# A change to a kernel

A Trainium2 kernel in raw Bass. Each change is traced through the code before it is run; then its result is given, and at the end why.

## The inputs

From the reference program:

~~~python
kernel_name = 'mk_vit_tower_cls_d1_tok_img1024_r4_1e375f'
~~~

The reference program's inputs, by name, type and shape:

~~~text
x: float32 [8, 512, 256, 4]
cls_tok: float32 [1, 1, 256]
L0_tok_weight: float32 [256, 4]
L0_tok_weighted_sum: float32 [256, 256]
L0_attn_w_qkv: float32 [768, 256]
L0_attn_b_qkv: float32 [768]
L0_attn_w_out: float32 [256, 256]
L0_attn_b_out: float32 [256]
L0_ffn_W_router: float32 [256, 8]
L0_ffn_W_gate: float32 [8, 256, 512]
L0_ffn_b_gate: float32 [8, 512]
L0_ffn_W_up: float32 [8, 256, 512]
L0_ffn_b_up: float32 [8, 512]
L0_ffn_W_out: float32 [8, 512, 256]
L0_ffn_b_out: float32 [8, 256]
~~~

## The kernel

This version passes the check below. Parts that the changes do not touch are left out, as marked.

~~~python
import concourse.bass as bass
from concourse import mybir
from contextlib import ExitStack
F32 = mybir.dt.float32
F16 = mybir.dt.float16
BF16 = mybir.dt.bfloat16
I32 = mybir.dt.int32
U32 = mybir.dt.uint32
ALU = mybir.AluOpType
ACT = mybir.ActivationFunctionType
AX = mybir.AxisListType
B, S, C, D1 = 8, 512, 256, 4
NH, HD = 16, 16
E, M, TOPK = 8, 512, 2
P = 128
KC = C // P
XC = C * D1 // P
MC = M // P
GU = KC * 2 * M
TPB = S // P
NT = B * TPB + 1
NTOK = B * (S + 1)
# ... lines 23 to 25 left out
TR = RT * P
REG = NTOK + TR
NJ = (NTOK * TOPK + E * (TR - 1)) // TR
NR = NTOK // TR + 1
ROW = C + 2
# ... lines 31 to 38 left out
T_IOTA, T_BASE, T_TARGET, T_FAR = 0, E, 2 * E, 2 * E + TPB * TOPK
T_COLS = T_FAR + 1
# ... lines 41 to 51 left out
def wait(eng, sem, value):
    if not isinstance(value, int) or value > 0:
        eng.wait_ge(sem, value)
def apart(eng):
    eng.nop(nofuse=True)
class Chain:
    def __init__(self, eng, sem, per):
        self.eng, self.sem, self.per = eng, sem, per
# ... lines 60 to 66 left out
def is_cls(ts, ring=RING):
    return isinstance(ts[0], int) and ts[0] * ring + ts[1] == NT - 1
def rows_of(ts, ring=RING):
    return B if is_cls(ts, ring) else P
def at_tile(ts):
    return ts[0] * TRING + ts[1], ts[1], rows_of(ts, TRING)
def split_bias(dve, done, rows, parts, rest, one_hot):
# ... lines 74 to 79 left out
    for i in range(3):
        link(dve.tensor_copy(parts[:, i, :], rows if i == 0 else rest))
        if i < 2:
            link(dve.tensor_tensor(rest, rows if i == 0 else rest, parts[:, i, :], ALU.subtract))
    link(dve.tensor_scalar(parts[:, 0, :], parts[:, 0, :], one_hot[:, 0:1], None, ALU.mult))
    for i in (1, 2):
        link(dve.scalar_tensor_tensor(parts[:, 0, :], parts[:, i, :], one_hot[:, i:i + 1], parts[:, 0, :], ALU.mult, ALU.add))
def rows_at(ap, start, n):
    return ap[start:start + n, :] if isinstance(start, int) else ap[bass.ds(start, n), :]
def of_tile(t, n, r):
    return t[0:r, n, :] if isinstance(n, int) else t[0:r, bass.ds(n, 1), :].rearrange("p a c -> p (a c)")
def dyn_row(ap, n):
    if isinstance(n, int):
        return ap[n]
    return ap[bass.ds(n, 1)].rearrange("a p n -> (a p) n")
def vit_block(nc, x_t, cls, tok_w, tok_ws, w_qkv, b_qkv, w_o, b_o, w_router, w_gu, b_gate, b_up,
              w_down, b_down, ident, upper, table, steps, out):
    with ExitStack() as ctx:
        ctx.enter_context(nc.allow_low_precision("fp16 halves of fp32 values; masks of zeros and ones"))
        def sb(name, shape, dt=F32):
            return ctx.enter_context(nc.sbuf_tensor(name, shape, dt))
        routed = nc.dram_tensor("routed", [E * REG + TR, ROW], F32, kind="Internal").ap()
        expert_out = nc.dram_tensor("expert_out", [OUT_ROWS, C], F32, kind="Internal").ap()
# ... lines 103 to 128 stand in the diff
        def sem(name):
            return ctx.enter_context(nc.semaphore(name))
        xs = sb("xs", [P, 2, XC * P])
# ... lines 132 to 138 stand in the diff
        mv = sb("mv", [P, 2, 2])
        rstd = sb("rstd", [P, 2, 3])
        z1 = sb("z1", [P, 2, C])
        z1t = sb("z1t", [P, 2, KC, P])
# ... lines 143 to 149 left out
        tokws = prod[:, D1 * C:(D1 + KC) * C].rearrange("p (k c) -> p k c", k=KC)
        bias_rest = pq[0:3, 0, :, :].rearrange("p d a -> p (d a)")[:, 0:3 * C]
        bias_parts = sb("bias_parts", [3, 3, 3 * C], BF16)
        logits = sb("logits", [P, RING, NH * NH])
        lmax = sb("lmax", [P, NH])
        prob = sb("prob", [P, 2, NH * NH])
# ... lines 156 to 162 stand in the diff
        stats_done, eps_added, root_done, rstd_done = (sem(n) for n in ("stats_done", "eps_added", "root_done", "rstd_done"))
        z1_done, z1t_done, z1t_copied = sem("z1_done"), sem("z1t_done"), sem("z1t_copied")
        qkv_done, qkv_copied = sem("qkv_done"), sem("qkv_copied")
        pq_done, pq_summed, l_copied, logits_summed = (sem(n) for n in ("pq_done", "pq_summed", "l_copied", "logits_summed"))
# ... lines 167 to 172 left out
        N_CONSTS = 16 * 3
# ... lines 174 to 177 left out
        def _(sp):
            def load(dst, src, s):
                sp.dma_start(dst, src).then_inc(s, 16)
            load(tokw[:, :, :], tok_w.unsqueeze(0).broadcast_to([P, D1, C]), first_consts)
            load(tokws[:, :, :], tok_ws, first_consts)
            for t in range(2):
                load(xs[:, t, :], x_t[t], x_loaded[t])
            load(h[0:B, NT - 1, :], cls.broadcast_to([B, C]), cls_loaded)
            load(id32[:, :], ident, consts)
# ... lines 187 to 192 stand in the diff
                        wait(sp, h_done, n - 1)
                        load(xs[:, s % 2, :], dyn_row(x_t, n), x_loaded[s % 2])
                if ts := at(8):
                    n, s, r = at_tile(ts)
                    if is_cls(ts, TRING):
                        dst = att_dram[:, :, 0, :]
                    else:
                        b = ts[0] * (TRING // TPB) + s // TPB
                        dst = att_dram[b] if isinstance(b, int) else att_dram[bass.ds(b, 1)].rearrange("b h n d -> (b h) n d")
                        dst = dst[:, 1:, :].rearrange("h (p t) d -> p t h d", t=TPB)[:, s % TPB, :, :]
# ... lines 203 to 208 stand in the diff
        @block.gpsimd
        def _(pool):
            pool.memset(half[:, :], -0.5).then_inc(filled, 1)
            pool.memset(ones16[:, :], 1.0).then_inc(filled, 1)
            pool.wait_ge(filled, 1)
            def values(ts, first, heads, dst, done):
# ... lines 215 to 218 left out
                pool.tensor_tensor(dst, p_.unsqueeze(2).broadcast_to(shape), v_.unsqueeze(1).broadcast_to(shape), ALU.mult).then_inc(done, 1)
            def keys(ts, first, heads, dst, done):
# ... lines 221 to 224 left out
                pool.tensor_tensor(dst, q_.unsqueeze(2).broadcast_to(shape), k_.unsqueeze(1).broadcast_to(shape), ALU.mult).then_inc(done, 1)
            def step(at, u, m):
# ... lines 227 to 240 left out
                if ts := at(0):
# ... lines 242 to 244 left out
                    apart(pool)
                    pool.tensor_scalar(rstd[0:r, s % 2, 0:1], mv[0:r, s % 2, 1:2], EPS, None, ALU.add).then_inc(eps_added, 1)
                    pool.wait_ge(eps_added, n + 1)
                    pool.tensor_tensor(rstd[0:r, s % 2, 1:2], rstd[0:r, s % 2, 0:1], half[0:r, :], ALU.pow).then_inc(root_done, 1)
                    pool.wait_ge(root_done, n + 1)
                    apart(pool)
                    pool.tensor_scalar(rstd[0:r, s % 2, 2:3], mv[0:r, s % 2, 0:1], rstd[0:r, s % 2, 1:2], -1.0, ALU.mult, ALU.mult).then_inc(rstd_done, 1)
            pool.wait_ge(bias_split, 8)
            run(pool, step)
        @block.scalar
        def _(act):
            def copy(done, dst, src):
                act.activation(dst, src, ACT.Copy).then_inc(done, 1)
            def step(at, u, m):
                if ts := at(1):
# ... lines 260 to 262 left out
                    apart(act)
                    act.activation(z1[0:r, s % 2, :], of_tile(h, n, r), ACT.Identity, scale=rstd[0:r, s % 2, 1:2],
                                   bias=rstd[0:r, s % 2, 2:3]).then_inc(z1_done, 1)
# ... lines 266 to 269 left out
                if ts := at(5):
# ... lines 271 to 274 left out
                    act.activation(prob[0:r, s % 2, :], logits[0:r, s % RING, :], ACT.Exp, scale=SCALE).then_inc(prob_done, 1)
# ... lines 276 to 282 left out
                if ts := at(1):
# ... lines 284 to 286 left out
                    copy(z1t_copied, z1t[:, s % 2, :, 0:r], Z1T_BANK[:, 0:KC * P].rearrange("p (k t) -> p k t", k=KC)[:, :, 0:r])
                if (ts := at(-1)) and not is_cls(ts, TRING):
                    n, s, r = at_tile(ts)
                    act.wait_ge(h_done, n + 1)
                    apart(act)
                    copy(h_copied, of_tile(h, n, P), H_BANK[:, 0:C])
            run(act, step)
        @block.tensor
        def _(pe):
            def summed(bank, products, r, done):
                for i in range(HD):
                    last = pe.matmul(bank[0:r, 0:PE_HEADS * NH], id32[0:r, 0:r], products[:, i, :], start=i == 0, stop=i == HD - 1)
                last.then_inc(done, 1)
            def step(at, u, m):
# ... lines 301 to 310 left out
                if ts := at(2):
                    n, s, r = at_tile(ts)
                    if isinstance(n, int) and n == 0:
                        pe.wait_ge(filled, 2)
                        pe.wait_ge(bias_split, 8)
                    pe.wait_ge(z1t_copied, n + 1)
                    wait(pe, qkv_copied, n)
                    for bank, lo, hi in ((QK_BANK, 0, 2 * C), (V_BANK, 2 * C, 3 * C)):
                        pe.matmul(bank[0:r, 0:hi - lo], ones16[:, 0:r], bias_parts[:, 0, lo:hi], start=True, stop=False)
                        for c in range(KC):
                            last = pe.matmul(bank[0:r, 0:hi - lo], z1t[:, s % 2, c, 0:r], wqkv[:, c, lo:hi],
                                             start=False, stop=c == KC - 1)
                    last.then_inc(qkv_done, 1)
                if ts := at(1):
                    n, s, r = at_tile(ts)
                    if isinstance(n, int) and n == 0:
                        pe.wait_ge(consts, N_CONSTS)
                    pe.wait_ge(z1_done, n + 1)
                    wait(pe, z1t_copied, n)
                    for c in range(KC):
                        last = pe.transpose(Z1T_BANK[:, c * P:c * P + r], z1[0:r, s % 2, c * P:(c + 1) * P], id32[0:r, 0:r])
# ... lines 332 to 343 left out
        def _(dve):
            chain = {n: Chain(dve, links[n], per) for n, per in dict(stats=1, qk=1, max=1, sum=2).items()}
            dve.wait_ge(first_consts, 32)
            for d in range(D1):
                for c in range(KC):
                    dve.tensor_tensor(wtok[:, d * KC + c, :], tokws[:, c, :], tokw[:, d, :], ALU.mult).then_inc(wtok_ready, 1)
            dve.wait_ge(wtok_ready, XC)
            dve.wait_ge(consts, N_CONSTS)
            split_bias(dve, bias_split, bqkv[:, :], bias_parts, bias_rest, id32[0:3, 0:3])
            def shift(ts):
                n, s, r = at_tile(ts)
                dve.wait_ge(l_copied, n + 1)
                dve.wait_ge(logits_summed, n + 1)
                dve.wait_ge(mq_summed, n + 1)
                lg = logits[0:r, s % RING, :].rearrange("p (h g) -> p h g", h=NH)
                chain["max"].start(n)
                chain["max"].link(dve.tensor_reduce(lmax[0:r, :], lg, AX.X, ALU.max))
                dve.tensor_tensor(lg, lg, lmax[0:r, :].unsqueeze(2).broadcast_to([r, NH, NH]), ALU.subtract).then_inc(logits_done, 1)
# ... lines 362 to 367 stand in the diff
                k_ = qkv[0:r, s, C:2 * C].rearrange("p (g d) -> p g d", g=NH)
                dve.tensor_tensor(
                    prod[0:r, :].rearrange("p (h g d) -> p h g d", h=DVE_HEADS, g=NH),
                    q_.unsqueeze(2).broadcast_to([r, DVE_HEADS, NH, HD]),
                    k_.unsqueeze(1).broadcast_to([r, DVE_HEADS, NH, HD]), ALU.mult).then_inc(links["qk"], 1)
            def scale_result(ts):
# ... lines 374 to 380 left out
                dve.tensor_tensor(mine, mine, inv[:, 0:SUM_HEADS].unsqueeze(2).broadcast_to([r, SUM_HEADS, HD]), ALU.mult)
                dve.tensor_tensor(theirs, A_BANK[s % 2][0:r, 0:PE_HEADS * HD].rearrange("p (h d) -> p h d", h=PE_HEADS),
                                  inv[:, SUM_HEADS:].unsqueeze(2).broadcast_to([r, PE_HEADS, HD]), ALU.mult).then_inc(att_done, 1)
            def mixed_sum(ts, products, dst, done, summed):
                n, s, r = at_tile(ts)
                dve.wait_ge(done, n + 1)
                dve.tensor_reduce(dst[0:r, DVE_HEADS * NH:SUM_HEADS * NH], products[0:r, s % 2, :].rearrange("p (a d) -> p a d", d=HD),
                                  AX.X, ALU.add).then_inc(summed, 1)
            def qk_sum(ts):
                n, s, r = at_tile(ts)
                wait(dve, prob_done, n - 3)
                dve.wait_ge(links["qk"], n + 1)
                dve.tensor_reduce(logits[0:r, s % RING, 0:DVE_HEADS * NH], prod[0:r, :].rearrange("p (a d) -> p a d", d=HD),
                                  AX.X, ALU.add).then_inc(logits_summed, 1)
            def stats_of(ts):
# ... lines 396 to 401 left out
                apart(dve)
                chain["stats"].start(n)
                chain["stats"].link(dve.bn_stats(stats[0:r, s % 2, :], of_tile(h, n, r)))
                apart(dve)
                dve.bn_aggr(mv[0:r, s % 2, :], stats[0:r, s % 2, :]).then_inc(stats_done, 1)
            def attend(ts, before):
                n, s, r = at_tile(ts)
                dve.wait_ge(prob_done, n + 1)
                if before:
                    dve.wait_ge(logits_summed, at_tile(before)[0] + 1)
# ... lines 412 to 415 left out
                dve.tensor_tensor(
                    prod[0:r, :].rearrange("p (h d g) -> p h d g", h=DVE_HEADS, d=HD),
                    p_[:, 0:DVE_HEADS, :].unsqueeze(2).broadcast_to([r, DVE_HEADS, HD, NH]),
                    v_.unsqueeze(1).broadcast_to([r, DVE_HEADS, HD, NH]), ALU.mult).then_inc(prod_done, 1)
# ... lines 420 to 427 left out
            def step(at, u, m):
                if ts := at(5):
# ... lines 430 to 452 stand in the diff
        def sb(name, shape, dt=F32):
# ... lines 454 to 472 stand in the diff
        att = sb("att_rows", [P, TRING, C])
# ... lines 474 to 480 stand in the diff
        rl = sb("rl", [P, TPB, E])
        top = sb("top", [P, TPB, E])
# ... lines 483 to 496 left out
        target = sb("target", [P, TPB, TOPK])
        gmax = sb("gmax", [P, 5])
# ... lines 499 to 509 stand in the diff
        mask_done, rank_done, slot_done, rank_read = sem("mask_done"), sem("rank_done"), sem("slot_done"), sem("rank_read")
# ... lines 511 to 519 stand in the diff
        def preparing(u, m):
            if u % TPB:
                return None
            e = m * 2 + (3 + u // TPB)
            return None if isinstance(e, int) and not 0 <= e < E else e
        def at_group(ts):
            q, s = ts
            if is_cls(ts, TRING):
                return q * 2 + s // TPB, s // TPB, s, 1, B
            if s % TPB == TPB - 1:
                return q * 2 + s // TPB, s // TPB, s - (TPB - 1), TPB, P
# ... lines 531 to 546 stand in the diff
                    n, s, r = at_tile(ts)
                    q = ts[0]
                    wait(sp, attt_done, n + 1 - TRING)
                    apart(sp)
                    if is_cls(ts, TRING):
                        src = att_dram.rearrange("b h n d -> b (h n d)")[:, 0:C]
                    else:
# ... lines 554 to 563 stand in the diff
            run(sp, step)
            sp.wait_ge(pads_filled, RT + 1)
            sp.dma_start(routed[E * REG:, :].rearrange("(p t) r -> p t r", t=RT), pad_rows[:, :, :]).then_inc(padded, 16)
            sp.wait_ge(pad_at_done, 1)
            for e in range(E):
# ... lines 569 to 582 stand in the diff
            pool.tensor_copy(id16[:, :], id32[:, :]).then_inc(cast, 1)
            def weight_max(e):
                pool.wait_ge(gmax_done, e + 1)
                apart(pool)
                pool.partition_all_reduce(gmax[:, 1:2], gmax[:, 0:1], P, bass.bass_isa.ReduceOp.max).then_inc(gmax_all, 1)
            def inverse_root(ts):
                n, s, r = at_tile(ts)
                pool.wait_ge(stats2_done, n + 1)
                wait(pool, z2_done, n - 1)
# ... lines 592 to 598 stand in the diff
                    group = ts[0] * 2 + s // TPB + 1
                    pool.wait_ge(rows_copied, n + 1)
                    pool.wait_ge(weights_done, group)
                    pool.wait_ge(slot_done, group)
                    apart(pool)
                    for k in range(TOPK):
                        pool.indirect_dma_start(
                            out=routed[:, :],
# ... lines 607 to 616 left out
        def _(act):
            def copy(done, dst, src):
                act.activation(dst, src, ACT.Copy).then_inc(done, 1)
            def split_high(e):
                act.wait_ge(scale_done, e + 1)
                dst = gu_hi[:, e * GU:(e + 1) * GU] if isinstance(e, int) else gu_hi[:, bass.ds(e * GU, GU)]
                act.activation(dst, gu_in[:, :], ACT.Copy, scale=gmax[:, 4:5]).then_inc(gu_hi_done, 1)
            def step(at, u, m):
                if ts := at(3):
                    n, s, r = at_tile(ts)
                    act.wait_ge(z2_done, n + 1)
                    wait(act, scattered[s], 16 * TOPK * ts[0])
                    act.activation(zx[0:r, s, 0, 0:C].bitcast(F16)[:, 0:C], z2[0:r, s % 2, :], ACT.Copy, scale=ZS).then_inc(high_done, 1)
# ... lines 630 to 635 left out
                if ts := at(3):
                    n, s, r = at_tile(ts)
                    act.wait_ge(z2t_done, n + 1)
                    wait(act, rl_done, n - 1)
                    copy(z2t_copied, z2t[:, s % 2, :, 0:r], Z2T_BANK[:, 0:KC * P].rearrange("p (k t) -> p k t", k=KC)[:, :, 0:r])
                if ts := at(4):
                    n, s, r = at_tile(ts)
                    act.wait_ge(low_done, n + 1)
                    act.activation(zx[0:r, s, 1, 0:C].bitcast(F16), zx[0:r, s, 0, 0:C].bitcast(F16), ACT.Copy).then_inc(rows_copied, 1)
                if ts := at(0):
                    n, s, r = at_tile(ts)
# ... lines 647 to 652 stand in the diff
        @block.tensor
        def _(pe):
            def transpose(bank, src, r):
                for c in range(KC):
                    last = pe.transpose(bank[:, c * P:c * P + r], src[0:r, c * P:(c + 1) * P], id32[0:r, 0:r])
                return last
# ... lines 659 to 664 stand in the diff
                    for c in range(KC):
                        last = pe.matmul(Y_BANK[0:r, 0:C], attt[:, s % 2, c, 0:r], wo[:, c, :], start=False, stop=c == KC - 1)
                    last.then_inc(y_done, 1)
                if ts := at(3):
                    n, s, r = at_tile(ts)
                    pe.wait_ge(z2_done, n + 1)
                    wait(pe, z2t_copied, n)
                    transpose(Z2T_BANK, z2[:, s % 2, :], r).then_inc(z2t_done, 1)
# ... lines 673 to 682 left out
                if ts := at(4):
# ... lines 684 to 687 left out
                    for c in range(KC):
                        last = pe.matmul(RL_BANK[s // TPB][0:r, (s % TPB) * E:(s % TPB + 1) * E], z2t[:, s % 2, c, 0:r], wr[:, c, :],
                                         start=c == 0, stop=c == KC - 1)
                    last.then_inc(rl_done, 1)
                if ts := at(0):
                    n, s, r = at_tile(ts)
# ... lines 694 to 709 stand in the diff
            def weight_size(e):
                dve.wait_ge(gu_loaded, 16 * (e + 1))
                dve.tensor_reduce(gmax[:, 0:1], gu_in[:, :], AX.X, ALU.max, apply_absolute_value=True).then_inc(gmax_done, 1)
            def weight_scale(e):
                c = chain["scale"]
# ... lines 715 to 719 left out
                c.link(dve.tensor_scalar(gmax[:, 4:5], gmax[:, 3:4], WS, None, ALU.mult))
                inv = inv_scale[:, e:e + 1] if isinstance(e, int) else inv_scale[:, bass.ds(e, 1)]
                b = bu[:, e * MC:(e + 1) * MC] if isinstance(e, int) else bu[:, bass.ds(e * MC, MC)]
                dve.tensor_scalar(inv, gmax[:, 2:3], 1.0 / (WS * ZS), None, ALU.mult)
                dve.tensor_scalar(b, b, gmax[:, 4:5], ZS, ALU.mult, ALU.mult).then_inc(scale_done, 1)
            def split_low(e):
                dve.wait_ge(gu_hi_done, e + 1)
                lo, hi = ((t[:, e * GU:(e + 1) * GU] if isinstance(e, int) else t[:, bass.ds(e * GU, GU)]) for t in (gu_lo, gu_hi))
                dve.scalar_tensor_tensor(lo, gu_in[:, :], gmax[:, 4:5], hi, ALU.mult, ALU.subtract).then_inc(gu_split, 1)
            def residual(ts):
                n, s, r = at_tile(ts)
                dve.wait_ge(y_done, n + 1)
                row = of_tile(h, n, r)
                dve.tensor_tensor(row, Y_BANK[0:r, 0:C], row, ALU.add).then_inc(h2_done, 1)
                dve.wait_ge(h2_done, n + 1)
                apart(dve)
                chain["stats2"].start(n)
# ... lines 737 to 749 stand in the diff
                halves = zx[0:r, s, 0, 0:C].bitcast(F16)
                dve.scalar_tensor_tensor(halves[:, C:], z2[0:r, s % 2, :], ZS, halves[:, 0:C], ALU.mult, ALU.subtract).then_inc(low_done, 1)
            def route(g, odd_, s0, tiles, r, n):
# ... lines 753 to 757 left out
                apart(dve)
# ... lines 759 to 761 left out
                apart(dve)
# ... lines 763 to 766 left out
                dve.tensor_tensor(below[0:r, 0:tiles, :], top[0:r, 0:tiles, :], top[0:r, 0:tiles, 0:1].broadcast_to([r, tiles, E]),
                                  ALU.subtract).then_inc(below_done, 1)
# ... lines 769 to 772 left out
                c.link(dve.tensor_tensor(mask[0:r, odd_, 0:tiles, :, :],
                                         tab[0:r, T_IOTA:T_IOTA + E].unsqueeze(1).unsqueeze(1).broadcast_to(every),
                                         top_f[0:r, 0:tiles, :].unsqueeze(3).broadcast_to(every), ALU.is_equal))
                wait(dve, rank_done, g)
                dve.tensor_tensor(mask16[0:r, 0:tiles, :], mask[0:r, odd_, 0:tiles, 0, :], mask[0:r, odd_, 0:tiles, 1, :], ALU.add).then_inc(mask_done, 1)
            def weights_of(g, odd_, s0, tiles, r):
# ... lines 779 to 785 left out
                c.link(dve.tensor_tensor(pk[0:r, 0:tiles, :], ex[0:r, odd_, 0:tiles, 0:TOPK],
                                         total[0:r, 1, 0:tiles].unsqueeze(2).broadcast_to(both), ALU.mult))
# ... lines 788 to 790 left out
                dve.tensor_tensor(zx[0:r, places, :, C], pk[0:r, 0:tiles, :], den[0:r, 1, 0:tiles].unsqueeze(2).broadcast_to(both),
                                  ALU.mult).then_inc(weights_done, 1)
                dve.tensor_scalar(target[:, :, :], target[:, :, :], float(TOPK * TPB * P), None, ALU.add)
            def slots_of(g, odd_, s0, tiles, r):
# ... lines 795 to 797 left out
                c.link(dve.tensor_tensor(ranks[0:r, 0:tiles, :], R_BANK[0:r, 0:tiles * E].rearrange("p (t e) -> p t e", t=tiles),
                                         count[0:r, :].unsqueeze(1).broadcast_to([r, tiles, E]), ALU.add))
                c.link(dve.tensor_tensor(ranked[0:r, 0:tiles, :, :], mask[0:r, odd_, 0:tiles, :, :],
                                         ranks[0:r, 0:tiles, :].unsqueeze(2).broadcast_to([r, tiles, TOPK, E]), ALU.mult))
# ... lines 802 to 804 left out
            def step(at, u, m):
# ... lines 806 to 808 left out
                    residual(ts)
                if (ts := at(6)) and (of := at_group(ts)):
                    weights_of(*of)
# ... lines 812 to 819 stand in the diff
                    weight_scale(e)
                if (e := preparing((u - 2) % TRING, m)) is not None and u >= 2:
                    split_low(e)
            run(dve, step)
            c = chain["table"]
            c.start(0)
            dve.wait_ge(rank_read, NT // TPB + 1)
            dve.tensor_copy(pad_at[:, :], count[0:1, :]).then_inc(pad_at_done, 1)
            rows_, tiles_, end_, begin_, start_ = (n_f[:, i, :] for i in range(5))
            c.link(dve.tensor_tensor(rows_, count[0:1, :], tab[0:1, T_BASE:T_BASE + E], ALU.subtract))
            c.link(dve.tensor_tensor(tiles_cmp[:, :, :], rows_.unsqueeze(2).broadcast_to([1, E, NR]),
                                     steps_in[:, NJ:].unsqueeze(1).broadcast_to([1, E, NR]), ALU.is_gt))
            c.link(dve.tensor_reduce(tiles_, tiles_cmp[:, :, :], AX.X, ALU.add))
            c.link(dve.tensor_tensor_scan(end_, tiles_, tiles_, 0.0, ALU.add, ALU.bypass))
            c.link(dve.tensor_tensor(begin_, end_, tiles_, ALU.subtract))
            c.link(dve.scalar_tensor_tensor(start_, begin_, -float(TR), tab[0:1, T_BASE:T_BASE + E], ALU.mult, ALU.add))
            j_ = steps_in[:, 0:NJ]
            j_b = j_.unsqueeze(2).broadcast_to([1, NJ, E])
            past, reached, mine = (sel[:, i, :, :] for i in range(3))
            c.link(dve.tensor_tensor(past, j_b, end_.unsqueeze(1).broadcast_to([1, NJ, E]), ALU.is_ge))
            c.link(dve.tensor_tensor(reached, j_b, begin_.unsqueeze(1).broadcast_to([1, NJ, E]), ALU.is_ge))
            c.link(dve.tensor_tensor(mine, reached, past, ALU.subtract))
            c.link(dve.tensor_tensor(mine, mine, start_.unsqueeze(1).broadcast_to([1, NJ, E]), ALU.mult))
# ... lines 843 to 845 left out
            c.link(dve.scalar_tensor_tensor(row_, j_, float(TR), tmp_, ALU.mult, ALU.add))
            c.link(dve.tensor_scalar(used_, expert_, float(E), None, ALU.is_lt))
            c.link(dve.tensor_scalar(row_, row_, -float(E * REG), None, ALU.add))
            c.link(dve.tensor_tensor(row_, row_, used_, ALU.mult))
            c.link(dve.tensor_scalar(step_tab[:, NJ:], row_, float(E * REG), None, ALU.add))
            c.link(dve.tensor_scalar(step_tab[:, 0:NJ], expert_, float(E - 1), None, ALU.min))
def expert_stage(nc, kept, routed, expert_out):
    gu_hi, gu_lo, down, bg, bu, bd = (kept[n] for n in ("gu_hi", "gu_lo", "down", "bg", "bu", "bd"))
    inv_scale, id16, step_tab, banks = (kept[n] for n in ("inv_scale", "id16", "step_tab", "banks"))
    GU_BANK, ZT_BANK, Y_BANK = banks[0:4], banks[4:6], banks[6:8]
    with ExitStack() as ctx:
        def sb(name, shape, dt=F32):
            return ctx.enter_context(nc.sbuf_tensor(name, shape, dt))
        def sem(name):
            return ctx.enter_context(nc.semaphore(name))
        zg = sb("zg", [P, RING, RT, ROW])
        zt = sb("zt", [P, 2, 2 * KC, TR], F16)
        sg = sb("sg", [P, MC, TR])
        hid = sb("hid", [P, 2, MC, TR])
# ... lines 865 to 871 left out
        def expert(eng, n):
            return eng.value_load(step_tab[0:1, n:n + 1] if isinstance(n, int) else step_tab[0:1, bass.ds(n, 1)],
                                  min_val=0, max_val=E - 1)
        def run(eng, step):
            pipeline(eng, NJ, 2, 1, 6, step)
        @block.sync
        def _(sp):
            def step(at, u, m):
                if ts := at(-2):
                    q, s = ts
                    n = q * RING + s
                    wait(sp, stored[s % 2], 16 * RT * (2 * q + s // 2 - 1))
                    i = NJ + n
                    row = sp.value_load(step_tab[0:1, i:i + 1] if isinstance(i, int) else step_tab[0:1, bass.ds(i, 1)],
                                        min_val=0, max_val=E * REG)
                    sp.dma_start(zg[:, s, :, :], routed[bass.ds(row, TR), :].rearrange("(p t) r -> p t r", t=RT)).then_inc(loaded[s], 16)
            run(sp, step)
        @block.gpsimd
        def _(pool):
            def step(at, u, m):
                if ts := at(1):
                    q, s = ts
                    n = q * RING + s
                    for t in range(RT):
                        pool.wait_ge(yw_done, n * RT + t + 1)
                        apart(pool)
# ... lines 898 to 902 left out
            pool.wait_ge(stored[0], 16 * RT * (NJ // 2))
            pool.wait_ge(stored[1], 16 * RT * (NJ // 2))
        @block.scalar
        def _(act):
            def step(at, u, m):
# ... lines 908 to 911 left out
                for c in range(MC):
                    if at(0):
                        act.wait_ge(gu_done, n * MC + c + 1)
                        wait(act, hid_done, n * MC + c + 1 - MC)
                        act.activation(sg[:, c, :], GU_BANK[c][:, 0:TR], ACT.Silu,
                                       scale=inv_scale[:, bass.ds(e, 1)], bias=bg[:, bass.ds(e * MC + c, 1)]).then_inc(silu_done, 1)
                    if c == 0 and (ts := at(1)):
                        q1, s1 = ts
                        wait(act, stored[s1 % 2], 16 * RT * (2 * q1 + s1 // 2))
                        for t in range(RT):
                            act.wait_ge(ye_done, (q1 * RING + s1) * RT + t + 1)
                            act.activation(yw[:, s1 % 2, t, :], ye[:, s1 % 2, t, :], ACT.Copy, scale=zg[:, s1, t, C:C + 1]).then_inc(yw_done, 1)
                if ts := at(-1):
# ... lines 925 to 927 left out
                    wait(act, gu_done, (n - 1) * MC)
# ... lines 929 to 931 left out
        def _(dve):
            def step(at, u, m):
                if ts := at(1):
# ... lines 935 to 937 left out
                    for t in range(RT):
                        dve.wait_ge(y_done, n * RT + t + 1)
                        wait(dve, yw_done, (n - 2) * RT + t + 1)
                        dve.scalar_tensor_tensor(ye[:, s % 2, t, :], Y_BANK[t][:, 0:C], inv_scale[:, bass.ds(e, 1)],
                                                 bd[:, bass.ds(e * C, C)], ALU.mult, ALU.add).then_inc(ye_done, 1)
                if ts := at(0):
# ... lines 944 to 947 left out
                    for c in range(MC):
                        dve.wait_ge(silu_done, n * MC + c + 1)
                        dve.scalar_tensor_tensor(hid[:, s % 2, c, :], GU_BANK[c][:, TR:2 * TR], bu[:, bass.ds(e * MC + c, 1)],
                                                 sg[:, c, :], ALU.add, ALU.mult).then_inc(hid_done, 1)
            run(dve, step)
        @block.tensor
        def _(pe):
            def step(at, u, m):
# ... lines 956 to 959 left out
                def gate_up(c):
                    wait(pe, hid_done, n * MC + c + 1 - MC)
                    for half_ in range(2):
                        dst = GU_BANK[c][:, half_ * TR:(half_ + 1) * TR]
                        for k in range(KC):
                            at_ = e * GU + (k * 2 * M + half_ * M + c * P)
                            hi, lo = gu_hi[:, bass.ds(at_, P)], gu_lo[:, bass.ds(at_, P)]
                            z_hi, z_lo = zt[:, s % 2, k, :], zt[:, s % 2, KC + k, :]
                            pe.matmul(dst, hi, z_hi, start=k == 0, stop=False)
                            pe.matmul(dst, hi, z_lo, start=False, stop=False)
                            last = pe.matmul(dst, lo, z_hi, start=False, stop=k == KC - 1)
                    last.then_inc(gu_done, 1)
                def project(c):
                    pe.wait_ge(hid_done, n * MC + c + 1)
                    for t in range(RT):
                        if c == 0:
                            wait(pe, ye_done, (n - 1) * RT + t + 1)
                        last = pe.matmul(Y_BANK[t][:, 0:C], hid[:, s % 2, c, t * P:(t + 1) * P],
                                         down[:, bass.ds(e * (MC * C) + c * C, C)], start=c == 0, stop=c == MC - 1)
                        if c == MC - 1:
                            last.then_inc(y_done, 1)
                if at(0):
                    pe.wait_ge(zt_copied, n + 1)
                    for c in range(MC):
# ... lines 984 to 986 left out
                if ts := at(-1):
# ... lines 988 to 991 left out
                    for t in range(RT):
                        halves = zg[:, s1, t, 0:C].bitcast(F16)
                        for c in range(2 * KC):
                            last = pe.transpose(bank[:, c * TR + t * P:c * TR + (t + 1) * P], halves[:, c * P:(c + 1) * P], id16[:, :])
                    last.then_inc(zt_done, 1)
                if at(0):
                    project(MC - 2)
                    project(MC - 1)
            run(pe, step)
def dyn_batch(ap, n):
    if isinstance(n, int):
        return ap[n]
    return ap[bass.ds(n, 1)].rearrange("a p t n -> (a p) t n")
def combine_stage(nc, expert_out, h, out):
    SP_ = S // P
    with ExitStack() as ctx:
        def sb(name, shape, dt=F32):
            return ctx.enter_context(nc.sbuf_tensor(name, shape, dt))
        def sem(name):
            return ctx.enter_context(nc.semaphore(name))
# ... lines 1012 to 1021 left out
        def _(sp):
            sp.dma_start(cls_eo[:, :, :], expert_out[TOPK * B * S:, :].rearrange("(b k) c -> b k c", k=TOPK)).then_inc(cls_in, 16)
            def load(m):
                for s in range(2):
                    wait(sp, summed, m * 2 + s - 1)
                    sp.dma_start(eo[:, s, :, :, :].rearrange("p t k c -> p t (k c)"), dyn_batch(eo_v, m * 2 + s)).then_inc(in_loaded[s], 16)
            load(0)
            with sp.Fori(1, B // 2) as m:
                load(m)
        @block.vector
        def _(dve):
# ... lines 1033 to 1036 left out
            def add(m):
                for s in range(2):
# ... lines 1039 to 1043 left out
                    tiles = h[:, b:b + SP_, :] if isinstance(b, int) else h[:, bass.ds(b, SP_), :]
# ... lines 1045 to 1049 left out
        def _(act):
            act.wait_ge(cls_sum, 2)
            act.dma_start(out[:, 0, :], cls_eo[:, 1, :]).then_inc(cls_out, 16)
            with act.Fori(0, B // 2) as m:
                for s in range(2):
                    act.wait_ge(summed, m * 2 + s + 1)
                    dst = out[bass.ds(m * 2 + s, 1), 1:, :].rearrange("b (p s) c -> (b p) (s c)", s=SP_)
                    act.dma_start(dst, oo[:, s, :, :].rearrange("p s c -> p (s c)")).then_inc(out_stored[s], 16)
# ... lines 1058 to 1060 left out
def kernel(x, cls_tok, L0_tok_weight, L0_tok_weighted_sum, L0_attn_w_qkv, L0_attn_b_qkv, L0_attn_w_out, L0_attn_b_out,
# ... lines 1062 to 1067 left out
    a = {k: np.asarray(v) for k, v in dict(
        x=x, cls=cls_tok, tw=L0_tok_weight, tws=L0_tok_weighted_sum, wqkv=L0_attn_w_qkv, bqkv=L0_attn_b_qkv,
        wo=L0_attn_w_out, bo=L0_attn_b_out, wr=L0_ffn_W_router, wg=L0_ffn_W_gate, bg=L0_ffn_b_gate, wu=L0_ffn_W_up,
        bu=L0_ffn_b_up, wd=L0_ffn_W_out, bd=L0_ffn_b_out).items()}
    perm = np.concatenate([np.arange(2 * C), 2 * C + np.arange(C).reshape(NH, HD).T.ravel()])
    gu = np.stack([a["wg"], a["wu"]], 2).reshape(E, KC, P, 2 * M).transpose(0, 2, 1, 3).reshape(E, P, GU)
    table = np.zeros((P, T_COLS), np.float32)
# ... lines 1075 to 1078 left out
    arrays = dict(
        x_t=a["x"].reshape(B, P, TPB, KC, P, D1).transpose(0, 2, 4, 5, 3, 1).reshape(NT - 1, P, XC * P),
        cls=a["cls"].reshape(1, C),
        tok_w=a["tw"].T,
        tok_ws=chunked(a["tws"].T),
        w_qkv=chunked(a["wqkv"][perm].T),
        b_qkv=a["bqkv"][perm].reshape(1, 3 * C),
        w_o=chunked(a["wo"].T),
        b_o=a["bo"].reshape(1, C),
        w_router=chunked(a["wr"]),
        w_gu=gu,
        b_gate=a["bg"].reshape(E, MC, P).transpose(2, 0, 1).reshape(P, E * MC),
        b_up=a["bu"].reshape(E, MC, P).transpose(2, 0, 1).reshape(P, E * MC),
        w_down=a["wd"].reshape(E, MC, P, C).transpose(2, 0, 1, 3).reshape(P, E * MC * C),
        b_down=a["bd"].reshape(1, E * C),
        ident=np.eye(P, dtype=np.float32),
        upper=np.triu(np.ones((P, P), np.float32), 1),
        table=table,
        steps=np.concatenate([np.arange(NJ), TR * np.arange(NR)]).astype(np.float32).reshape(1, -1),
# ... lines 1098 to 1106 left out
~~~

## The check

Each version is built for the chip and then run in the instruction-level simulator with its race detector on. The run must end, and the outputs must be finite and agree with the reference within bounds. A version can fail by a data race, a semaphore race, a deadlock, NaN or inf, wrong values, a read of memory that it has not written, or a refusal by the build. The simulator fills memory that was never written with NaN and refuses most reads of bytes that still belong to an earlier tile.

## Change 1, to the kernel above

~~~diff
--- before.py
+++ after.py
@@ -103,26 +103,35 @@
         att_dram = nc.dram_tensor("att_dram", [B, NH, S + 1, HD], F32, kind="Internal").ap()
         h = sb("h", [P, NT, C])
         banks = [ctx.enter_context(nc.psum_tensor(f"bank{i}", [P, 512], F32)) for i in range(8)]
-        attend_stage(nc, banks, x_t, cls, tok_w, tok_ws, w_qkv, b_qkv, ident, h, att_dram)
-        kept = dict(
+        later = dict(
+            wo=(sb("wo", [P, KC, C]), w_o),
+            bo=(sb("bo", [3, C]), b_o.broadcast_to([3, C])),
+            wr=(sb("wr", [P, KC, E]), w_router),
+            tab=(sb("tab", [P, T_COLS]), table),
+            id32=(sb("id32", [P, P]), ident),
+            upper32=(sb("upper32", [P, P]), upper),
+            steps_in=(sb("steps_in", [1, NJ + NR]), steps),
+            bu=(sb("bu", [P, E * MC]), b_up),
+            bg=(sb("bg", [P, E * MC]), b_gate),
+            down=(sb("down", [P, E * MC * C]), w_down),
+            bd=(sb("bd", [P, E * C]), b_down.broadcast_to([P, E * C])),
+        )
+        attend_stage(nc, banks, later, x_t, cls, tok_w, tok_ws, w_qkv, b_qkv, h, att_dram)
+        kept = {name: t for name, (t, _) in later.items()} | dict(
             gu_hi=sb("gu_hi", [P, E * GU], F16),
             gu_lo=sb("gu_lo", [P, E * GU], F16),
-            down=sb("down", [P, E * MC * C]),
-            bg=sb("bg", [P, E * MC]),
-            bu=sb("bu", [P, E * MC]),
-            bd=sb("bd", [P, E * C]),
             inv_scale=sb("inv_scale", [P, E]),
             id16=sb("id16", [P, P], F16),
             step_tab=sb("step_tab", [1, 2 * NJ], I32),
             banks=banks,
         )
-        route_stage(nc, kept, w_o, b_o, w_router, w_gu, b_gate, b_up, w_down, b_down, ident, upper, table, steps,
-                    h, att_dram, routed)
+        route_stage(nc, kept, w_gu, h, att_dram, routed)
         expert_stage(nc, kept, routed, expert_out)
         combine_stage(nc, expert_out, h, out)
-def attend_stage(nc, banks, x_t, cls, tok_w, tok_ws, w_qkv, b_qkv, ident, h, att_dram):
+def attend_stage(nc, banks, later, x_t, cls, tok_w, tok_ws, w_qkv, b_qkv, h, att_dram):
     H_BANK, QK_BANK, V_BANK, Z1T_BANK = banks[0:4]
     L_BANK, A_BANK = banks[4:6], banks[6:8]
+    id32, ident = later["id32"]
     with ExitStack() as ctx:
         def sb(name, shape, dt=F32):
             return ctx.enter_context(nc.sbuf_tensor(name, shape, dt))
@@ -132,7 +141,6 @@
         wtok = sb("wtok", [P, XC, C])
         wqkv = sb("wqkv", [P, KC, 3 * C])
         bqkv = sb("bqkv", [3, 3 * C])
-        id32 = sb("id32", [P, P])
         ones16 = sb("ones16_a", [3, P], BF16)
         half = sb("half", [P, 1])
         stats = sb("stats", [P, 2, 6])
@@ -156,7 +164,7 @@
         psums = sb("psums", [P, NH])
         pinv = sb("pinv", [P, RING, NH])
         att = sb("att", [P, TRING, C])
-        first_consts, consts = sem("first_consts"), sem("consts")
+        first_consts, consts, later_consts = sem("first_consts"), sem("consts"), sem("later_consts")
         filled, wtok_ready, bias_split = sem("filled"), sem("wtok_ready"), sem("bias_split_a")
         x_loaded = [sem("x_loaded0"), sem("x_loaded1")]
         cls_loaded, h_done, h_copied = sem("cls_loaded"), sem("h_done"), sem("h_copied")
@@ -187,6 +195,10 @@
             load(wqkv[:, :, :], w_qkv, consts)
             load(bqkv[:, :], b_qkv.broadcast_to([3, 3 * C]), consts)
             def step(at, u, m):
+                if (ts := at(-2)) and isinstance(ts[0], int) and at_tile(ts)[0] == 4:
+                    for name, (dst, src) in later.items():
+                        if name != "id32":
+                            load(dst[:], src, later_consts)
                 if (ts := at(-2)) and not is_cls(ts, TRING):
                     n, s, r = at_tile(ts)
                     if not isinstance(n, int) or n >= 2:
@@ -203,6 +215,7 @@
                     sp.wait_ge(att_done, n + 1)
                     sp.dma_start(dst, att[0:r, s, :].rearrange("p (h d) -> p h d", h=NH)).then_inc(att_stored[s], 16)
             run(sp, step)
+            sp.wait_ge(later_consts, 16 * (len(later) - 1))
             for s in range(TRING):
                 tiles = (NT - 1 - s) // TRING + 1
                 sp.wait_ge(att_stored[s], 16 * tiles)
@@ -362,6 +375,7 @@
             def qk_product(ts):
                 n, s, r = at_tile(ts)
                 dve.wait_ge(qkv_copied, n + 1)
+                wait(dve, logits_summed, n)
                 wait(dve, att_summed, n - 3)
                 chain["qk"].start(n)
                 q_ = qkv[0:r, s, 0:DVE_HEADS * HD].rearrange("p (h d) -> p h d", h=DVE_HEADS)
@@ -430,23 +444,23 @@
                     shift(ts)
                 if ts := at(4):
                     mixed_sum(ts, mq, logits[:, ts[1] % RING, :], mq_done, mq_summed)
-                if ts := at(3):
-                    qk_product(ts)
                 if ts := at(8):
                     scale_result(ts)
                 if ts := at(7):
                     mixed_sum(ts, mv_, att[:, ts[1], :], mv_done, mv_summed)
                 if ts := at(3):
-                    qk_sum(ts)
+                    qk_product(ts)
                 if ts := at(0):
                     stats_of(ts)
+                if ts := at(3):
+                    qk_sum(ts)
                 if ts := at(6):
                     attend(ts, at(3))
             run(dve, step)
-def route_stage(nc, kept, w_o, b_o, w_router, w_gu, b_gate, b_up, w_down, b_down, ident, upper, table, steps,
-                h, att_dram, routed):
+def route_stage(nc, kept, w_gu, h, att_dram, routed):
     gu_hi, gu_lo, inv_scale, id16 = kept["gu_hi"], kept["gu_lo"], kept["inv_scale"], kept["id16"]
     bu, step_tab, banks = kept["bu"], kept["step_tab"], kept["banks"]
+    wo, bo, wr, tab, id32, upper32, steps_in = (kept[n] for n in ("wo", "bo", "wr", "tab", "id32", "upper32", "steps_in"))
     ATTT_BANK, Y_BANK, Z2T_BANK, R_BANK = banks[0:4]
     RL_BANK = banks[4:6]
     with ExitStack() as ctx:
@@ -454,19 +468,12 @@
             return ctx.enter_context(nc.sbuf_tensor(name, shape, dt))
         def sem(name):
             return ctx.enter_context(nc.semaphore(name))
-        wo = sb("wo", [P, KC, C])
-        bo = sb("bo", [3, C])
         bo_rest = sb("bo_rest", [3, C])
         bo_parts = sb("bo_parts", [3, 3, C], BF16)
-        wr = sb("wr", [P, KC, E])
         gu_in = sb("gu_in", [P, GU])
-        tab = sb("tab", [P, T_COLS])
-        id32 = sb("id32b", [P, P])
-        upper32 = sb("upper32", [P, P])
         upper16 = sb("upper16", [P, P], BF16)
         ones16 = sb("ones16", [P, P], BF16)
         half = sb("half_b", [P, 1])
-        steps_in = sb("steps_in", [1, NJ + NR])
         sel = sb("sel", [1, 3, NJ, E])
         tiles_cmp = sb("tiles_cmp", [1, E, NR])
         step_f = sb("step_f", [1, 4, NJ])
@@ -474,7 +481,7 @@
         attt = sb("attt", [P, 2, KC, P])
         stats2 = sb("stats2", [P, 2, 6])
         mv2 = sb("mv2", [P, 2, 2])
-        rstd2 = sb("rstd2", [P, 2, 2])
+        rstd2 = sb("rstd2", [P, 2, 3])
         z2 = sb("z2", [P, 2, C])
         z2t = sb("z2t", [P, 2, KC, P])
         zx = sb("zx", [P, TRING, TOPK, ROW])
@@ -499,11 +506,12 @@
         pad_rows = sb("pad_rows", [P, RT, ROW])
         pad_at = sb("pad_at", [1, E], I32)
         n_f = sb("n_f", [1, 5, E])
-        consts, filled, cast, pads_filled = sem("consts_b"), sem("filled_b"), sem("cast"), sem("pads_filled")
+        filled, cast, pads_filled = sem("filled_b"), sem("cast"), sem("pads_filled")
         bias_split = sem("bias_split")
         att_loaded = [sem(f"att_loaded{s}") for s in range(TRING)]
         attt_done, attt_copied, y_done, h2_done = sem("attt_done"), sem("attt_copied"), sem("y_done"), sem("h2_done")
         stats2_done, eps2_added, rstd2_done, z2_done = (sem(n) for n in ("stats2_done", "eps2_added", "rstd2_done", "z2_done"))
+        root2_done = sem("root2_done")
         high_done, low_done, rows_copied = sem("high_done"), sem("low_done"), sem("rows_copied")
         z2t_done, z2t_copied, rl_done, rl_read = sem("z2t_done"), sem("z2t_copied"), sem("rl_done"), sem("rl_read")
         below_done, ex_done, weights_done = sem("below_done"), sem("ex_done"), sem("weights_done")
@@ -511,9 +519,8 @@
         scattered = [sem(f"scattered{s}") for s in range(TRING)]
         gu_loaded, gmax_done, gmax_all = sem("gu_loaded"), sem("gmax_done"), sem("gmax_all")
         scale_done, gu_hi_done, gu_split = sem("scale_done"), sem("gu_hi_done"), sem("gu_split")
-        pad_at_done, padded, expert_loaded = sem("pad_at_done"), sem("padded"), sem("expert_loaded")
+        pad_at_done, padded = sem("pad_at_done"), sem("padded")
         links = {n: sem(f"{n}_link") for n in ("stats2", "sort", "weight", "slot", "scale", "table")}
-        N_CONSTS = 16 * 8
         block = ctx.enter_context(nc.Block())
         def run(eng, step):
             pipeline(eng, NT, 1, 9, TRING + 4, step, odd=1, ring=TRING)
@@ -531,16 +538,6 @@
             return None
         @block.sync
         def _(sp):
-            def load(dst, src, s):
-                sp.dma_start(dst, src).then_inc(s, 16)
-            load(id32[:, :], ident, consts)
-            load(wo[:, :, :], w_o, consts)
-            load(bo[:, :], b_o.broadcast_to([3, C]), consts)
-            load(wr[:, :, :], w_router, consts)
-            load(tab[:, :], table, consts)
-            load(steps_in[:, :], steps, consts)
-            load(upper32[:, :], upper, consts)
-            load(bu[:, :], b_up, consts)
             att_rows = att_dram.rearrange("b h n d -> (b h n d)").rearrange("(r c) -> r c", c=C)
             def step(at, u, m):
                 if ts := at(-1):
@@ -554,10 +551,6 @@
                         batch = q * (TRING // TPB) + s // TPB
                         src = rows_at(att_rows, batch * (S + 1) + 1, S).rearrange("(p t) c -> p t c", t=TPB)[:, s % TPB, :]
                     sp.dma_start(att[0:r, s, :], src).then_inc(att_loaded[s], 16)
-                if (ts := at(0)) and isinstance(ts[0], int) and at_tile(ts)[0] == 0:
-                    load(kept["bg"][:, :], b_gate, expert_loaded)
-                    load(kept["down"][:, :], w_down, expert_loaded)
-                    load(kept["bd"][:, :], b_down.broadcast_to([P, E * C]), expert_loaded)
                 if (e := preparing(u, m)) is not None:
                     wait(sp, gu_split, e)
                     sp.dma_start(gu_in[:, :], dyn_row(w_gu, e)).then_inc(gu_loaded, 16)
@@ -569,14 +562,12 @@
                 row = sp.value_load(pad_at[0:1, e:e + 1], min_val=e * REG, max_val=e * REG + NTOK)
                 sp.dma_start(routed[bass.ds(row, TR), :].rearrange("(p t) r -> p t r", t=RT), pad_rows[:, :, :]).then_inc(padded, 16)
             sp.wait_ge(padded, 16 * (E + 1))
-            sp.wait_ge(expert_loaded, 48)
         @block.gpsimd
         def _(pool):
             pool.memset(half[:, :], -0.5).then_inc(filled, 1)
             pool.memset(ones16[:, :], 1.0).then_inc(filled, 1)
             pool.memset(pad_rows[:, :, :], 0.0).then_inc(pads_filled, 1)
             pool.wait_ge(pads_filled, 1)
-            pool.wait_ge(consts, N_CONSTS)
             for t in range(RT):
                 pool.tensor_copy(pad_rows[:, t, ROW - 1:ROW].bitcast(U32), tab[:, T_FAR:T_FAR + 1]).then_inc(pads_filled, 1)
             pool.tensor_copy(upper16[:, :], upper32[:, :]).then_inc(cast, 1)
@@ -592,7 +583,10 @@
                 apart(pool)
                 pool.tensor_scalar(rstd2[0:r, s % 2, 0:1], mv2[0:r, s % 2, 1:2], EPS, None, ALU.add).then_inc(eps2_added, 1)
                 pool.wait_ge(eps2_added, n + 1)
-                pool.tensor_tensor(rstd2[0:r, s % 2, 1:2], rstd2[0:r, s % 2, 0:1], half[0:r, :], ALU.pow).then_inc(rstd2_done, 1)
+                pool.tensor_tensor(rstd2[0:r, s % 2, 1:2], rstd2[0:r, s % 2, 0:1], half[0:r, :], ALU.pow).then_inc(root2_done, 1)
+                pool.wait_ge(root2_done, n + 1)
+                apart(pool)
+                pool.tensor_scalar(rstd2[0:r, s % 2, 2:3], mv2[0:r, s % 2, 0:1], rstd2[0:r, s % 2, 1:2], -1.0, ALU.mult, ALU.mult).then_inc(rstd2_done, 1)
             def step(at, u, m):
                 if ts := at(9):
                     n, s, r = at_tile(ts)
@@ -647,6 +641,14 @@
                     act.wait_ge(attt_done, n + 1)
                     wait(act, y_done, n - 1)
                     copy(attt_copied, attt[:, s % 2, :, 0:r], ATTT_BANK[:, 0:KC * P].rearrange("p (k t) -> p k t", k=KC)[:, :, 0:r])
+                if ts := at(2):
+                    n, s, r = at_tile(ts)
+                    act.wait_ge(rstd2_done, n + 1)
+                    wait(act, z2t_done, n - 1)
+                    wait(act, low_done, n - 1)
+                    apart(act)
+                    act.activation(z2[0:r, s % 2, :], of_tile(h, n, r), ACT.Identity, scale=rstd2[0:r, s % 2, 1:2],
+                                   bias=rstd2[0:r, s % 2, 2:3]).then_inc(z2_done, 1)
                 if (e := preparing((u - 2) % TRING, m)) is not None and u >= 2:
                     split_high(e)
             run(act, step)
@@ -659,6 +661,10 @@
             def step(at, u, m):
                 if ts := at(1):
                     n, s, r = at_tile(ts)
+                    if isinstance(n, int) and n == 0:
+                        pe.wait_ge(cast, 2)
+                        pe.wait_ge(filled, 2)
+                        pe.wait_ge(bias_split, 8)
                     pe.wait_ge(attt_copied, n + 1)
                     wait(pe, h2_done, n)
                     pe.matmul(Y_BANK[0:r, 0:C], ones16[0:3, 0:r], bo_parts[:, 0, :], start=True, stop=False)
@@ -694,16 +700,11 @@
                     pe.wait_ge(att_loaded[s], 16 * (ts[0] + 1))
                     wait(pe, attt_copied, n)
                     transpose(ATTT_BANK, att[:, s, :], r).then_inc(attt_done, 1)
-            pe.wait_ge(consts, N_CONSTS)
-            pe.wait_ge(cast, 2)
-            pe.wait_ge(filled, 2)
-            pe.wait_ge(bias_split, 8)
             run(pe, step)
         @block.vector
         def _(dve):
             chain = {n: Chain(dve, links[n], per) for n, per in
                      dict(stats2=1, sort=4, weight=5, slot=3, scale=4, table=20).items()}
-            dve.wait_ge(consts, N_CONSTS)
             dve.tensor_copy(count[:, :], tab[:, T_BASE:T_BASE + E])
             dve.tensor_copy(target[:, :, :].rearrange("p t k -> p (t k)"), tab[:, T_TARGET:T_FAR])
             split_bias(dve, bias_split, bo[:, :], bo_parts, bo_rest[:, :], id32[0:3, 0:3])
@@ -737,13 +738,6 @@
                 chain["stats2"].link(dve.bn_stats(stats2[0:r, s % 2, :], row))
                 apart(dve)
                 dve.bn_aggr(mv2[0:r, s % 2, :], stats2[0:r, s % 2, :]).then_inc(stats2_done, 1)
-            def normalise2(ts):
-                n, s, r = at_tile(ts)
-                dve.wait_ge(rstd2_done, n + 1)
-                wait(dve, z2t_done, n - 1)
-                wait(dve, low_done, n - 1)
-                dve.tensor_scalar(z2[0:r, s % 2, :], of_tile(h, n, r), mv2[0:r, s % 2, 0:1], rstd2[0:r, s % 2, 1:2],
-                                  ALU.subtract, ALU.mult).then_inc(z2_done, 1)
             def split_row(ts):
                 n, s, r = at_tile(ts)
                 dve.wait_ge(high_done, n + 1)
@@ -812,8 +806,6 @@
                     slots_of(*of)
                 if ts := at(3):
                     split_row(ts)
-                if ts := at(2):
-                    normalise2(ts)
                 if (e := preparing(u, m)) is not None:
                     weight_size(e)
                 if (e := preparing((u - 1) % TRING, m)) is not None and u:
~~~

### Trace

1. Hunks in order.
- `vit_block`: a `later` dict of eleven tensors is allocated before `attend_stage`. `kept` merges them, and the signatures of the stages change.
- Attend allocations: `id32` now comes from `later`, and a semaphore `later_consts` is added.
- Attend SP: the other ten tensors are loaded when `at(-2)` gives n = 4, with a wait for them after `run`.
- Attend DVE: `qk_product` gains `wait(dve, logits_summed, n)`. The order becomes scale_result, mixed_sum on `mv_`, qk_product, stats_of, qk_sum, attend.
- Route allocations: the moved tensors go, `rstd2` becomes [P,2,3], `root2_done` is added, and `consts_b` and `expert_loaded` go.
- Route SP, Pool, PE and DVE: constant loads and waits are removed. PE takes its `cast`/`filled`/`bias_split` waits at n = 0.
- Route Pool: a third op writes `rstd2[...,2:3]` from `mv2`.
- Route ACT: `z2` is now written at(2), at the end of its row stages.
- Route DVE: `normalise2` is removed with its waits.

2. Does the load of `later` fire exactly once? Its condition is `isinstance(ts[0], int) and at_tile(ts)[0] == 4`. With `at(-2)`, tile 4 comes at step 2. At step 2 the stage `at(8)` would name tile -6, so this step cannot be a loop body common to all stages and must be a peeled one with integers. The dict has wo, bo, wr, tab, id32, upper32, steps_in, bu, bg, down, bd: 11. Ten loads add 160, and `16 * (len(later) - 1)` is 160. The wait can be met, and only by all ten.

3. Do route's engines see those bytes without `consts`? SP waits for 160 before leaving the attend block. The old code handed `expert_loaded`, waited for by SP alone, to engines of the next stage, so the block's end is what carries it. `id32` is covered in attend by `consts`, for which PE and DVE wait, `N_CONSTS = 16 * 3` matching ident, w_qkv and b_qkv. Names match: `id32`, `wo`, `bo`, `tab`, `steps_in` and the rest come from `kept`.

4. Space. The attend stage gains `down` 8·4·256·4 = 32 KiB, `bd` 8 KiB, `wo` 2 KiB, `bo` 1 KiB and small ones, about 44 KiB. The sizes of qkv, prod, pq and mq are in left-out lines, so the total cannot be formed. Route grows by little: most of this was already in it.

5. `prod` under the new DVE order. qk_product(n) writes `prod`, after `att_summed` n-3 and now `logits_summed` n. At n = 1 this asks for one qk_sum, issued in the previous step by DVE itself, so it does not block. stats_of between product and sum touches h, `stats`, `mv`. qk_sum still waits `links["qk"]` n+1. attend then waits `logits_summed` for the tile at(3) before overwriting `prod`. The read and write of `prod` stay ordered.

6. Could stats_of before qk_sum make a cycle? h for tile k comes from ACT's at(-1) in step k-1, whose shown DVE input is the shift at the top of DVE's step k-1. The new position only asks for earlier steps. Lines of stats_of are left out, but no printed producer for it needs qk_sum of the same step.

7. The new ACT op in route. `act.activation(z2..., ACT.Identity, scale=rstd2[...1:2], bias=rstd2[...2:3])` uses [P,1] pointers in SBUF, which ScalarE allows. It waits `rstd2_done` n+1, `z2t_done` n-1 and `low_done` n-1. Slot s%2 of `z2` was last tile n-2, read by PE (n-1 transposes), by DVE's split_row (`low_done` n-1) and by ACT's own high copy, which low_done follows. The algebra is rstd·h − mean·rstd, as before. Pool's rewrite of `rstd2` waits `z2_done` n-1, so tile n-2 has been consumed. These close.

8. What went with `normalise2`? It held `dve.wait_ge(rstd2_done, n + 1)` on DVE. `mv2` has two slots: DVE's `bn_aggr` writes slot n%2, and Pool reads it in inverse_root, now as late as the op writing `rstd2[...,2:3]`. Which wait keeps `bn_aggr` of tile n behind Pool's reads of tile n-2? residual is fully printed: it waits `y_done` n+1, then its own `h2_done` n+1, then the own-link chain. None comes from Pool.
The old code was covered: with residual at(1) (its stage line is left out; PE's y at(1) and the z2 at(2) place it there), step k-1 ran normalise2 of tile k-3, waiting `rstd2_done` k-2, before residual of tile k-1 in step k.

9. Is there a transitive path now? By hand for n = 2, step 3: `bn_aggr` writes `mv2[:,0]`, which Pool reads for tile 0.
- `y_done` 3 follows `attt_copied` 3, an ACT copy at(0) in ACT's step 2. ACT's z2 of tile 0 is at(2) of the same step 2, placed after that copy, so the copy does not wait for `rstd2_done` 1.
- PE's step 3 starts with Y; its z2 transpose of tile 0 comes later in that step.
- DVE's split_row of tile 0, which through `high_done` 1 implies z2 and rstd2, is at(3), after residual in step 3.

A middle trip, residual of tile 10 in step 11, needs Pool done with tile 8. The last split_row before it is step 10's, tile 7; PE's last z2 transpose is tile 7; ACT's copy of tile 10 precedes z2 of tile 8. Every path falls one tile short. The last trip, tile 32 against tile 30, has the same distances. weight_scale waits `gmax_all` only in some steps.
The Trainium skill says engines run independently and meet only through semaphores, so nothing orders Pool's read of `mv2` against this write.

10. Correction to consider: if residual stood at(2), split_row of the previous step would cover it. PE's Y at(1), with `wait(pe, h2_done, n)` in the next step, and z2 at(2) fit at(1) far better.

11. PE's moved waits: at n = 0, `cast` 2, `filled` 2 and `bias_split` 8 precede the first Y matmul, the first printed reader of ones16 and bo_parts. The earlier transposes need only `id32` and att. These close.

12. Weighing: the one open place is `mv2`, rewritten by `bn_aggr` two tiles later with the removed `rstd2_done` wait unreplaced. The values would usually come out right, but the race detector should report the unordered pair first. Attend's space is the lesser doubt. The forecast is a data race.

Verdict before the run: it fails with a data race (chance of passing: 14 in 100).

### Result

The version failed with a data race.

~~~text
RaceCondition: Single-core race (core 0)
WRITE(mv2) without proper synchronization with prior op READ(mv2) which is Pool instruction #252, but this WRITE is only synchronized with Pool instructions through #250.
Prior Instruction I-4426 :  PL TensorScalarPtr out=[dt.float32@rstd2_set+3:[[6, 128], [1, 1]]] in=[dt.float32@mv2_set+3:[[4, 128], [1, 1]], 0.00001] op0=AluOpType.add reverse0=False op1=AluOpType.bypass reverse1=False apply_transpose=False is_tensor_scalar_addr=False is_scalar_tensor_tensor=False is_tensor_tensor_scan=False negate_second_output=False  update:S[eps2_added]++1
Current Instruction I-6109 : DVE BNStatsAggregate out=[dt.float32@mv2_set+2:[[4, 128], [1, 2]]] in=[dt.float32@stats2_set+6:[[12, 128], [1, 6]]]  update:S[stats2_done]++1
~~~

## Trying a fix

Step 8 found this fault and step 9 traced it. Prior read I-4426 is Pool's eps add on `mv2`, Pool instruction #252; current write I-6109 is `bn_aggr`, synchronized only through #250. `wait(dve, rstd2_done, n - 1)` in residual covers all of Pool's reads of that slot.

~~~diff
--- before.py
+++ after.py
@@ -731,4 +731,5 @@
                 n, s, r = at_tile(ts)
                 dve.wait_ge(y_done, n + 1)
+                wait(dve, rstd2_done, n - 1)
                 row = of_tile(h, n, r)
                 dve.tensor_tensor(row, Y_BANK[0:r, 0:C], row, ALU.add).then_inc(h2_done, 1)
~~~

Pool increments `rstd2_done` on its last read of `mv2`, so count n-1 means tile n-2 is fully read before `bn_aggr` of tile n. Pool's work for tile n-2 needs only `stats2_done` n-1 and `z2_done` n-3, both earlier, so no cycle is expected. The risk is a second fault that this race hid, perhaps behind other waits lost with `normalise2` or in left-out lines; it is the smaller weight. Chance of passing: 85 in 100.

The patched version passed the check.

The run confirms that `wait(dve, rstd2_done, n - 1)` cures the race in the simulator; the patched version was not run on a chip. Placed before the add into `row`, the wait gives up that add's and `bn_stats`'s overlap with Pool; only `bn_aggr` needs it. The forecast's "needs only" is false: `inverse_root` also waits for its own `eps2_added` and `root2_done`, and Pool's earlier work comes first. No hunk was tested alone.

## Why change 1 failed

A buffer slot may be rewritten only after the other engine's reads of it are ordered before the write. The Trainium skill's architecture page says that engines meet only through semaphores and that unsynchronised access is a real hazard. Before the change, `normalise2` supplied that order on DVE with `dve.wait_ge(rstd2_done, n + 1)`. A chip could normalise with the wrong tile's statistics if Pool lagged; not run.

The trace in hindsight. The verdict was right. Step 8 decided it, by listing the wait that left with `normalise2`; that step holds on the printed lines. Step 9 looked for another order along the PE, ACT and DVE paths, but its "Every path falls one tile short" is too wide. In a step where `preparing((u - 2) % TRING, m)` gives an expert, ACT's `split_high` stands after its z2 of tile n-2, and DVE's `split_low` waits for `gu_hi_done` before the next step's residual of tile n. That orders Pool's reads of tile n-2 before that `bn_aggr`. It happens only in some steps, so it does not replace the lost wait; which steps they are rests on the left-out `pipeline`.

Step 9's trip for tile 2 concerns slot 0, while the message reports slot 1; the run does not show that the earlier trip was unordered. Three more points rested on left-out lines: the stage of residual (steps 8 and 10), the place of the `gmax_all` wait (step 9), and the body of stats_of (step 6). The patched version, which keeps every hunk of the change, settles the doubt about attend's space and the moved constant loads for the build and the simulator.

To carry over. When work moves from one engine to another, list the waits that leave the old engine, and for each two-slot buffer that engine still writes, check that some remaining wait covers the other engines' reads from two tiles before.
